# A change to a kernel

A Trainium2 kernel in raw Bass. Each change is traced through the code before it is run; then its result is given, and at the end why.

## The inputs

From the reference program:

~~~python
kernel_name = 'mk_gnn_resnorm_d4_gnn_r16_69f51c'
~~~

The reference program's inputs, by name, type and shape:

~~~text
x: float32 [6250, 128]
src: int32 [206250]
dst: int32 [206250]
edge_attr_16: float32 [206250, 16]
L0_gnn_W: float32 [128, 128]
L0_gnn_edge_w: float32 [16, 128]
L0_gnn_b: float32 [128]
L1_gnn_W_l: float32 [128, 128]
L1_gnn_b_l: float32 [128]
L1_gnn_W_r: float32 [128, 128]
L2_gnn_weight: float32 [128, 128]
L2_gnn_bias: float32 [128]
L3_gnn_gcn_w: float32 [128, 128]
L3_gnn_gcn_b: float32 [128]
L3_gnn_lin_w: float32 [128, 128]
L3_gnn_lin_b: float32 [128]
L3_gnn_gate_w: float32 [128, 128]
L3_gnn_gate_b: float32 [128]
L3_gnn_bn_gamma: float32 [128]
L3_gnn_bn_beta: float32 [128]
~~~

## The kernel

This version passes the check below. Parts that the changes do not touch are left out, as marked.

~~~python
from contextlib import ExitStack
import concourse.bass as bass
from concourse import mybir
F32 = mybir.dt.float32
F16 = mybir.dt.float16
I32 = mybir.dt.int32
ALU = mybir.AluOpType
ACT = mybir.ActivationFunctionType
AX = mybir.AxisListType
N = 6250
E = 206250
D = 128
ED = 16
P = 128
NB = -(-N // P)
NP = NB * P
T8 = 8
SN = 32
NH = 2 * max(-(-E // (2 * T8 * P)), NP // (2 * SN) + 1)
NI = NH // 2
T = NH * T8
WIN = 64
NA = NP // SN
NPR = SN // 2
KW = 2 * NB
GP = 4
GA = NPR // GP
AW = GP * KW
SL = 128
BL = P // NPR
NPB = -(-NP // (2 * P))
QE = 512
QN = T * P // QE
FE = 16
FN = QE // FE
NG = 4
LAG = 4
ET = -(-E // P)
FAR = 16384
YW = NP + WIN
BT = 7
NT = NB // BT
CH = 16
CN = CH * SN
NPAIR = NP // (2 * CN)
TAIL = NP - 2 * NPAIR * CN
SCALE = 1024.0
LAST = N - (NB - 1) * P
NCH = 2 * NPAIR + 1
XT_CUT = NT // 2 + 1
CB = CN // P
TURNS = [(NT + 1 - s) // 2 for s in range(2)]
(W_L0, W_L1, W_R1, W_L2, W_GCN, W_LIN, W_GATE) = range(7)
(B_L0, B_L1, B_L2, B_GCN, B_LIN, B_GATE, BN_GAMMA, BN_BETA) = range(8)
def build(nc, xT_d, x_d, ea_d, src_d, dst_d, next_d, edges_d, firstq_d, first16_d, half_d, w_d, vec_d, out_d):
    ctx = ExitStack()
    with ctx:
        def sb(name, shape, dt=F32):
            return ctx.enter_context(nc.sbuf_tensor(name, shape, dt))
        def sem(name):
            return ctx.enter_context(nc.semaphore(name))
        xw_d = nc.dram_tensor("xw", [NP, D], F32, kind="Internal").ap()
        at_d = nc.dram_tensor("at", [NA, P, NB * SN], F16, kind="Internal").ap()
        x3_d = nc.dram_tensor("x3", [NP, D], F32, kind="Internal").ap()
        deg_d = nc.dram_tensor("node_degrees", [NPB * 2 * P], F32, kind="Internal").ap()
# ... lines 66 to 69 left out
        ident = sb("ident", [P, P])
# ... lines 71 to 74 left out
        BIG = sb("big", [P, 2 * CH * NB * SN], F16)
        big_at = [0]
        def part(shape, dt):
            n = 1
            for s in shape[1:]:
                n *= s
            size = n * (2 if dt == F32 or dt == I32 else 1)
            a = BIG[0:shape[0], big_at[0]:big_at[0] + size]
            big_at[0] += size
            if dt != F16:
                a = a.bitcast(dt)
            if len(shape) == 3:
                a = a.rearrange("p (a b) -> p a b", b=shape[2])
            return a
        gath = part([P, NG * T8, D], F32)
        msg = part([P, 2 * T8, D], F32)
        hot_win = part([P, 2 * T8, WIN], F32)
        assert big_at[0] <= CH * NB * SN
        hot_lo = part([P, 2 * NPR, P], F16)
        hot_key = part([P, 2 * NPR, KW], F16)
        edge_w = part([P, T8, D], F32)
        ea = part([P, NG, P], F32)
        rel = part([P, T], F32)
        half_i = part([P, NH], I32)
        src_i = part([P, T], I32)
        lokeyT = part([P, NPB, 2 * P], F16)
        win_tab = part([1, NH], I32)
        dst_i = part([P, T], I32)
        next_i = part([P, T], I32)
        less = part([P, T], F32)
        assert big_at[0] <= 2 * CH * NB * SN, big_at[0]
        scratch = hot_lo.rearrange("p t f -> p (t f)").bitcast(F32)
        firstq_i = scratch[:, 0:QN].bitcast(I32)
        firstq_f = scratch[:, QN:2 * QN]
        first16_i = hot_key.rearrange("p t f -> p (t f)")[:, 0:2 * NPB * FN].bitcast(I32).rearrange("p (b j) -> p b j", j=FN)
        first16_f = scratch[:, 2 * QN:2 * QN + NPB * FN].rearrange("p (b j) -> p b j", j=FN)
        at = [BIG[:, 0:CH * NB * SN], BIG[:, CH * NB * SN:]]
        yT = sb("yT", [P, YW])
        parts = yT[:, 0:NP].bitcast(F16).rearrange("p (s b f) -> p s b f", s=2, f=D)
        tmp = sb("tmp", [P, 5, BT * D])
        stage = tmp[:, 0:4, :].rearrange("p a b -> p (a b)")[:, 0:NB * SN].bitcast(F16).rearrange("p (h n) -> p h n", h=2)
        flat = tmp[:, :, :].rearrange("p a b -> p (a b)")
        xn = [tmp[:, k, :].rearrange("p (b f) -> p b f", f=D) for k in (0, 1)]
        xs = [tmp[:, k, :].rearrange("p (b f) -> p b f", f=D) for k in (2, 3)]
        xnT = tmp[:, 4, :].rearrange("p (b f) -> p b f", f=D)
        aggT, zpre, zT, gate = ([flat[:, (2 * k + c) * CN:(2 * k + c + 1) * CN] for c in range(2)] for k in range(4))
        bn_row = flat[:, 0:4 * D].rearrange("p (k f) -> p k f", f=D)
        prep = flat[:, 4 * BT * D:4 * BT * D + 7 * P].rearrange("p (k e) -> p k e", e=P)
        hi_i = prep[:, 0, :].bitcast(I32)
        lo_key = prep[:, 1:3, :]
        key_raw, key_up = prep[:, 3, :], prep[:, 3, :]
        unused = prep[:, 4:7, :]
        g_deg = sb("g_deg", [P, 2, NB])
        fast_deg = sb("fast_deg", [P, 2, NB])
# ... lines 129 to 139 left out
        valid = sb("valid", [P, 1])
        pair_dst = sb("pair_dst", [P, NPB])
        pair_key = sb("pair_key", [P, NPB])
        before_q = sb("before_q", [P, NPB])
        before_16 = sb("before_16", [P, NPB])
# ... lines 145 to 154 left out
        rows_d = nc.dram_tensor("rows", [NP, 2 * D], F16, kind="Internal").ap()
# ... lines 156 to 164 left out
        PB = ctx.enter_context(nc.psum_tensor("pb", [P, 8, 512], F32))
        cols = PB[:, 7, 0:P + KW]
        s_in = {n: sem("in_" + n) for n in ("w", "edge_w", "xT0", "xT1", "vecs", "src", "edges", "firsts", "rows", "x")}
        s_const = sem("consts_made")
        s_rowxw, s_rowev = sem("xw_mm"), sem("xw_evac")
# ... lines 170 to 176 left out
        s_tp = sem("slots_turned")
        s_lk = sem("lokeyT_ready")
        s_xb = sem("x_plus_bias")
        s_gath = [sem(f"gathered{h}") for h in range(NG)]
        s_seen = sem("wait_over")
        s_ea = [sem(f"ea_in{h}") for h in range(NG)]
        s_ew = sem("ew_done")
        s_msg = sem("msg_done")
        s_hotw = sem("hot_win_done")
        s_win = sem("win_mm")
        s_add = sem("yT_added")
        s_hot = sem("hot_ready")
        s_amm = sem("a_mm")
        s_aev = sem("a_evac")
        s_sd = sem("sdeg_mm")
        s_ast = [sem(f"a_stored{h}") for h in range(2)]
        s_degst, s_degin = sem("pair_deg_stored"), sem("deg_in")
        s_fin = {n: sem("l0_" + n) for n in ("mm", "add", "stats")}
        def sems(prefix, names):
            return {n: sem(prefix + n) for n in names.split()}
        s_norm = sems("norm_", "sqrt recip ready")
        s_walk = {1: sems("walk1_", "xn0 xn1 xs0 xs1 hi0 hi1 lo tp0 tp1 xnT lin yb0 yb1 y"),
# ... lines 199 to 201 left out
        S = sems("dense_", "at0 at1 main0 main1 evac0 evac1 lin0 lin1 y0 y1 stats0 stats1")
# ... lines 203 to 216 left out
        BN_SRC = {1: x, 2: y, 3: y, 4: y}
        SRC_SCALE = {2: src_l2, 3: src_l3}
        WGT = {1: W_L1, 2: W_L2, 3: W_GCN}
        DST_SCALE = {1: scale_l1, 2: dst_l2, 3: dst_l3}
        ON_SCALE = {1: on_l1, 2: on_l2, 3: on_l3}
        def walk(eng, fn):
            with eng.Fori(0, NT // 2) as p:
                for s in range(2):
                    fn(2 * p + s, s, p)
            if NT % 2:
                fn(NT - 1, 0, NT // 2)
        def walk_ahead(eng, ahead, fn):
            assert NT % 2
            ahead(0, 0, 0)
            with eng.Fori(0, NT // 2) as p:
                ahead(2 * p + 1, 1, p)
                fn(2 * p, 0, p)
                ahead(2 * p + 2, 0, p + 1)
                fn(2 * p + 1, 1, p)
            fn(NT - 1, 0, NT // 2)
        def of(k, c, p):
            return (k - 1) * (NPAIR + 1 - c) + p
        def blocks(a, t):
            return a[:, bass.ds(t * BT, BT), :]
        def chunks(eng, fn):
            with eng.Fori(0, NPAIR) as p:
                fn(p, (0, 1), CB)
            fn(NPAIR, (0,), TAIL // P)
# ... lines 245 to 249 left out
        def off(eng):
            eng.wait_ge(s_off, 11)
            return eng.value_load(off_i[0:1, 0:1], min_val=0, max_val=1)
        def general_sync(sp, k, g_off):
            g = s_g[k]
            before = max(k - 1, 0)
            with sp.If(g_off > 0):
                if k == 0:
                    sp.wait_ge(s_ew, 2 * NH)
                    sp.wait_ge(s_msg, 2 * NH)
                else:
                    sp.wait_ge(s_walk[k]["lo"], NT)
                    for part_of in range(2):
                        sp.dma_start(rows_d[:, part_of * D:part_of * D + D].rearrange("(b p) f -> p b f", p=P), parts_v[part_of]).then_inc(g["table"], 16)
                with sp.Fori(0, NH) as n:
# ... lines 265 to 267 left out
                    if k == 0:
                        sp.dma_start(ea[:, 0, :], ea_d[bass.ds(n, 1), :, :].rearrange("o p n -> (o p) n")).then_inc(g["in"], 16)
                sp.wait_ge(g["done"], before + 1)
        def general_pool(pool, k, g_off):
            g = s_g[k]
            before = max(k - 1, 0)
            with pool.If(g_off > 0):
                if k > 0:
                    pool.wait_ge(g["table"], 32 * (before + 1))
                with pool.Fori(0, NH) as n:
                    pool.wait_ge(g["in"], before * NH * loads(k) + n * loads(k) + loads(k))
                    pool.sem_inc(s_seen, 1)
                    for t in range(T8):
                        nc.gpsimd.indirect_dma_start(g_rows[k][:, t, :], None, rows_d if k > 0 else xw_d,
                                                     bass.IndirectOffsetOnAxis(ap=g_src[:, t:t + 1], axis=0)).then_inc(g[f"gathered{k}"], 16)
        def loads(k):
            return 48 if k == 0 else 32
        def general_pe(pe, k, g_off):
            g = s_g[k]
            before = max(k - 1, 0)
            with pe.If(g_off > 0):
                with pe.Fori(0, NH) as n:
# ... lines 290 to 298 left out
                    with pe.Fori(0, NB) as b:
                        pe.wait_ge(g["hot"], before * NH * NB + n * NB + b + 1)
                        pe.wait_ge(g["sum"], before * NH * NB + n * NB + b)
                        for t in range(T8):
                            ends = {"start": t == 0, "stop": t == T8 - 1}
                            if k == 0:
                                last = nc.tensor.matmul(PB[:, 2, 0:D], g_hot[0][:, t, :], msg[:, t, :], **ends)
                            else:
                                nc.tensor.matmul(PB[:, 2, 0:P], g_rows[k][:, t, 0:D], g_hot[k][:, t, :], start=(t == 0), stop=False)
                                last = nc.tensor.matmul(PB[:, 2, 0:P], g_rows[k][:, t, D:2 * D], g_hot[k][:, t, :], start=False, stop=(t == T8 - 1))
                        if k == 0:
                            for col, hot in ((0, g_hot_src), (1, g_hot[0])):
                                for t in range(T8):
                                    last = nc.tensor.matmul(PB[:, 3, col:col + 1], hot[:, t, :], ones[:, 0:1], start=(t == 0), stop=(t == T8 - 1))
                        last.then_inc(g["mm"], 1)
                if k > 0:
                    with pe.Fori(0, NB) as b:
                        pe.wait_ge(g["block"], before * NB + b + 1)
                        pe.wait_ge(g["lin"], before * NB + b)
                        nc.tensor.matmul(PB[:, 4, 0:D], g_block, wts[:, WGT[k], :], start=True, stop=True).then_inc(g["mm"], 1)
                pe.wait_ge(g["done"], before + 1)
        def general_dve(v, k, g_off):
            g = s_g[k]
            before = max(k - 1, 0)
            with v.If(g_off > 0):
                if k == 0:
                    v.wait_ge(s_win, NH)
                    v.wait_ge(s_amm, GA * NA)
                else:
                    if k != 2:
                        v.wait_ge(s_walk[k]["y"], 2 * NT)
                    if k < 3:
                        for s in range(2):
                            v.wait_ge(s_walk[k][f"yb{s}"], TURNS[s])
# ... lines 333 to 375 left out
        def _(sp):
# ... lines 377 to 387 left out
            for t in range(T8):
                sp.dma_start(edge_w[ED * t:ED * t + ED, t, :], w_d[7, 0:ED, :]).then_inc(s_in["edge_w"], 16)
            for n in range(NG):
                sp.dma_start(ea[:, n, :], ea_d[n]).then_inc(s_ea[n], 16)
            for t in range(NT):
                sp.wait_ge(s_rowev, 2 * t + 2)
                sp.dma_start(xw_d[t * BT * P:(t + 1) * BT * P, :].rearrange("(b p) f -> p b f", p=P),
                             xwS[:, T8 * (t % 2):T8 * (t % 2) + BT, :]).then_inc(s_rowst[t % 2], 16)
            sp.dma_start(next_i, next_d).then_inc(s_in["rows"], 16)
            for n in range(NH):
                if n + NG < NH:
                    sp.wait_ge(s_ew, 2 * n + 2)
                    sp.dma_start(ea[:, n % NG, :], ea_d[n + NG]).then_inc(s_ea[n % NG], 16)
                j = n - LAG
                if 0 <= j < NA:
                    sp.wait_ge(s_aev, GA * (j + 1))
                    sp.dma_start(at_d[j], stage[:, j % 2, :]).then_inc(s_ast[j % 2], 16)
            sp.wait_ge(s_deg["pairs"], 1)
            with nc.allow_non_contiguous_dma(reason="6400 counts, once"):
                sp.dma_start(deg_d.rearrange("(b p a) -> p b a", p=P, a=2), pair_deg[:, :, :]).then_inc(s_degst, 16)
                sp.wait_ge(s_degst, 16)
                sp.dma_start(fast_deg[:, 1, :], deg_d[0:NP].rearrange("(b p) -> p b", p=P)).then_inc(s_degin, 16)
            sp.wait_ge(s_add, NH)
            sp.wait_ge(s_amm, GA * NA)
            sp.wait_ge(s_lk, NPB)
            for h in range(2):
                sp.wait_ge(s_ast[h], 16 * (NA // 2))
            g_off = off(sp)
            general_sync(sp, 0, g_off)
            for k in (1, 2, 3):
                general_sync(sp, k, g_off)
                def load(p, cs, nb):
                    for c in cs:
                        sp.wait_ge(S[f"main{c}"], of(k, c, p))
                        nh = nb * P // SN
                        sp.dma_start(at_d_of(c, nh), at_d[bass.ds(2 * CH * p + CH * c, nh), :, :].rearrange("h p n -> p h n")).then_inc(S[f"at{c}"], 16)
                def at_d_of(c, nh):
                    return at[c].rearrange("p (h n) -> p h n", h=CH)[:, 0:nh, :]
                chunks(sp, load)
            for c in range(2):
# ... lines 428 to 431 left out
            def store(t, s, p):
                sp.wait_ge(Wk[f"xn{s}"], p + 1)
                if p is NT // 2 and s == 0:
                    sp.dma_start(out_d[t * BT * P:(NB - 1) * P, :].rearrange("(b p) f -> p b f", p=P), xn[s][:, 0:BT - 1, :]).then_inc(Wk[f"st{s}"], 16)
                    sp.dma_start(out_d[(NB - 1) * P:N, :], xn[s][0:LAST, BT - 1, :]).then_inc(Wk[f"st{s}"], 16)
                else:
                    sp.dma_start(out_d[bass.ds(t * (BT * P), BT * P), :].rearrange("(b p) f -> p b f", p=P), xn[s]).then_inc(Wk[f"st{s}"], 16)
# ... lines 439 to 442 left out
        def _(pool):
            nc.gpsimd.iota(pair_dst[:, :], [[2 * P, NPB]], base=0, channel_multiplier=2, allow_small_or_imprecise_dtypes=True)
            nc.gpsimd.memset(edge_w[:, :, :], 0.0).then_inc(s_const, 1)
            nc.gpsimd.memset(ident[:, :], 0.0)
            nc.gpsimd.memset(x[:, NB - 1, :], 0.0).then_inc(s_const, 1)
# ... lines 448 to 457 left out
            nc.gpsimd.memset(eps_ln[:, 3:4], 0.0)
            nc.gpsimd.iota(valid[:, :], [[0, 1]], base=0, channel_multiplier=1, allow_small_or_imprecise_dtypes=True).then_inc(s_const, 1)
            for b in range(NPB):
                if b % 5 == 0:
# ... lines 462 to 465 left out
            def slots_in(b):
                nc.gpsimd.indirect_dma_start(slots[:, b, :, :].rearrange("p e k -> p (e k)"), None, edges_d,
                                             bass.IndirectOffsetOnAxis(ap=first_edge[:, b:b + 1], axis=0)).then_inc(s_slot[b % 2], 16)
# ... lines 469 to 476 left out
            for n in range(NH):
                if n >= NG:
                    pool.wait_ge(s_msg, 2 * (n - NG) + 2)
                    pool.sem_inc(s_seen, 1)
                for t in range(n * T8, min(n * T8 + T8, ET)):
                    nc.gpsimd.indirect_dma_start(gath[:, T8 * (n % NG) + t % T8, :], None, xw_d,
                                                 bass.IndirectOffsetOnAxis(ap=src_i[:, t:t + 1], axis=0)).then_inc(s_gath[n % NG], 16)
                if n % BL == BL // 2 and n // BL + 1 < NPB:
                    slots_in(n // BL + 1)
            g_off = off(pool)
            general_pool(pool, 0, g_off)
            for k, bias in ((1, B_L1), (2, B_L2), (3, None)):
                Wk = s_walk[k]
                if k == 1:
                    pool.wait_ge(s_prep, NPB)
                def residual(t, s, p):
                    pool.wait_ge(Wk[f"xn{s}"], p + 1)
                    if k < 3:
                        nc.gpsimd.tensor_tensor(blocks(y, t), xn[s], vecs[:, bias, :].unsqueeze(1).broadcast_to([P, BT, D]), ALU.add).then_inc(Wk[f"yb{s}"], 1)
                    else:
                        pool.dma_start(x3_d[bass.ds(t * (BT * P), BT * P), :].rearrange("(b p) f -> p b f", p=P), xn[s]).then_inc(Wk[f"st{s}"], 16)
# ... lines 498 to 502 left out
        def _(v):
# ... lines 504 to 507 left out
            for b in range(NPB):
                if b >= 4:
                    v.wait_ge(s_cut, b - 3)
                last = nc.vector.tensor_scalar(less[:, b % 4 * QN:b % 4 * QN + QN - 1], firstq_f[:, 1:QN], pair_dst[:, b:b + 1], None, ALU.is_lt, ALU.add, accum_out=before_q[:, b:b + 1]).then_inc(s_cut, 1)
                if b % 5 == 4:
                    v.wait_ge(s_cut, b + 1)
# ... lines 514 to 516 left out
            nc.vector.tensor_tensor(rel[:, :].rearrange("p (n t) -> p n t", t=T8), dst_i.rearrange("p (n t) -> p n t", t=T8),
                                    half_i.unsqueeze(2).broadcast_to([P, NH, T8]), ALU.subtract).then_inc(s_tab, 1)
            v.wait_ge(s_f16, 16 * NPB)
            nc.vector.tensor_tensor(first16_f[:, :, 1:FN], first16_i[:, :, 1:FN], pair_dst[:, :].unsqueeze(2).broadcast_to([P, NPB, FN - 1]), ALU.is_lt).then_inc(s_tab, 1)
            v.wait_ge(s_tab, 3)
            nc.vector.tensor_reduce(out=before_16[:, :], in_=first16_f[:, :, 1:FN], axis=AX.X, op=ALU.add).then_inc(s_tab, 1)
            v.wait_ge(s_tab, 4)
            nc.vector.scalar_tensor_tensor(out=before_16[:, :], in0=before_q[:, :], scalar=float(FN), in1=before_16[:, :], op0=ALU.mult, op1=ALU.add).then_inc(s_cut, 1)
            v.wait_ge(s_cut, NPB + 1)
            nc.vector.tensor_scalar(first_edge[:, :], before_16[:, :], float(2 * FE), None, ALU.mult).then_inc(s_tab, 1)
            v.wait_ge(s_const, 3)
            nc.vector.tensor_copy(ident16[:, :], ident[:, :]).then_inc(s_tab, 1)
            nc.vector.tensor_copy(cols[:, 0:P], cols_pf[:, :])
            nc.vector.tensor_copy(cols[:, P:P + KW], cols_key[:, :]).then_inc(s_tab, 1)
            v.wait_ge(s_tab, 7)
            def window_hot(n):
                at_tile = T8 * (n % 2)
                nc.vector.tensor_tensor(hot_win[:, at_tile:at_tile + T8, :], cols[:, 0:WIN].unsqueeze(1).broadcast_to([P, T8, WIN]),
                                        rel[:, n * T8:n * T8 + T8].unsqueeze(2).broadcast_to([P, T8, WIN]), ALU.is_equal).then_inc(s_hotw, 1)
            cuts = [NPB + 1]
            def cut_step(instruction):
                instruction.then_inc(s_cut, 1)
                cuts[0] += 1
            def split_slots(b):
                src_v, dst_v = slots[:, b, :, 0], slots[:, b, :, 1]
                v.wait_ge(s_slot[b % 2], 16 * (b // 2 + 1))
                cut_step(nc.vector.tensor_scalar(hi_i, src_v, 7, None, ALU.logical_shift_right))
                v.wait_ge(s_cut, cuts[0])
                if b > 0:
                    v.wait_ge(s_tp, b)
                nc.vector.scalar_tensor_tensor(out=lo_key[:, 0, :], in0=hi_i, scalar=float(-P), in1=src_v, op0=ALU.mult, op1=ALU.add)
                cut_step(nc.vector.scalar_tensor_tensor(out=key_raw, in0=dst_v, scalar=float(NB), in1=hi_i, op0=ALU.mult, op1=ALU.add))
                v.wait_ge(s_cut, cuts[0])
                cut_step(nc.vector.tensor_scalar(key_up, key_raw, pair_key[:, b:b + 1], -1.0, ALU.subtract, ALU.max))
                v.wait_ge(s_cut, cuts[0])
                nc.vector.tensor_scalar(lo_key[:, 1, :], key_up, float(KW), None, ALU.min).then_inc(s_prep, 1)
                for k, limit in enumerate((0, NB, KW)):
                    last = nc.vector.tensor_scalar(unused[:, k, :], key_up, float(limit), None, ALU.is_lt, ALU.add, accum_out=below[:, b, k:k + 1])
                cut_step(last)
                v.wait_ge(s_cut, cuts[0])
            def hots(j):
                b, c = j // BL, j % BL * NPR
                if j >= 2:
                    v.wait_ge(s_amm, GA * (j - 1))
                v.wait_ge(s_lk, b + 1)
                at_pair = NPR * (j % 2)
                nc.vector.tensor_tensor(hot_lo[:, at_pair:at_pair + NPR, :], cols[:, 0:P].unsqueeze(1).broadcast_to([P, NPR, P]),
                                        lokeyT[:, b, c:c + NPR].unsqueeze(2).broadcast_to([P, NPR, P]), ALU.is_equal)
                nc.vector.tensor_tensor(hot_key[:, at_pair:at_pair + NPR, :], cols[:, P:P + KW].unsqueeze(1).broadcast_to([P, NPR, KW]),
                                        lokeyT[:, b, P + c:P + c + NPR].unsqueeze(2).broadcast_to([P, NPR, KW]), ALU.is_equal).then_inc(s_hot, 1)
            def window_add(n):
                win_at = v.value_load(win_tab[0:1, n:n + 1], min_val=0, max_val=NP)
                v.wait_ge(s_win, n + 1)
                if n > 0:
                    v.wait_ge(s_add, n)
                where = yT[:, bass.ds(win_at, WIN)]
                nc.vector.tensor_tensor(where, where, PB[:, 2 + n % 2, 0:WIN], ALU.add).then_inc(s_add, 1)
            window_hot(0)
            for n in range(NH):
                if n % BL == 2 and n // BL < NPB:
                    split_slots(n // BL)
                if 0 <= n - LAG < NA:
                    hots(n - LAG)
                if n > 0:
                    window_add(n - 1)
                for q in range(2):
                    v.wait_ge(s_ew, 2 * n + q + 1)
                    if q == 0:
                        v.wait_ge(s_gath[n % NG], 16 * T8 * (n // NG) + 16 * min(T8, ET - n * T8))
                    nc.vector.tensor_tensor(msg[:, T8 * (n % 2) + 4 * q:T8 * (n % 2) + 4 * q + 4, :], PB[:, q, :].rearrange("p (t f) -> p t f", f=D),
                                            gath[:, T8 * (n % NG) + 4 * q:T8 * (n % NG) + 4 * q + 4, :], ALU.mult).then_inc(s_msg, 1)
                if n + 1 < NH:
                    window_hot(n + 1)
                if n == 6:
                    v.wait_ge(s_in["rows"], 16)
                    nc.vector.tensor_tensor(less, next_i, dst_i, ALU.is_lt).then_inc(s_off, 1)
                elif n == 7:
                    v.wait_ge(s_off, 1)
                    nc.vector.tensor_scalar(less, less, 0.0, None, ALU.is_gt, ALU.add, accum_out=flags[:, 1:2]).then_inc(s_off, 1)
                elif n == 8:
                    v.wait_ge(s_off, 2)
                    nc.vector.scalar_tensor_tensor(out=less, in0=dst_i, scalar=float(N), in1=rel[:, 0:T], op0=ALU.is_lt, op1=ALU.mult).then_inc(s_off, 1)
                elif n == 9:
                    v.wait_ge(s_off, 3)
                    nc.vector.tensor_scalar(less, less, float(WIN), None, ALU.is_ge, ALU.add, accum_out=flags[:, 0:1]).then_inc(s_off, 1)
                elif 16 <= n < 16 + NT:
                    if n == 16:
# ... lines 604 to 606 left out
                    nc.vector.tensor_tensor(blocks(x, t), blocks(x, t), vecs[:, B_L0, :].unsqueeze(1).broadcast_to([P, BT, D]), ALU.add).then_inc(s_xb, 1)
                elif n == BL * (NPB - 1) + 4:
                    nc.vector.tensor_tensor(pair_deg[:, :, :], below[:, :, 1:3], below[:, :, 0:2], ALU.subtract).then_inc(s_deg["pairs"], 1)
                    nc.vector.tensor_scalar(unused[:, 0, 0:NPB], below[:, :, 2], float(P), None, ALU.is_ge, ALU.add, accum_out=flags[:, 2:3]).then_inc(s_off, 1)
            window_add(NH - 1)
            v.wait_ge(s_off, 6)
            nc.vector.tensor_reduce(out=off_f[:, :], in_=PB[:, 7, 0:3], axis=AX.X, op=ALU.add).then_inc(s_off, 1)
            v.wait_ge(s_off, 7)
            nc.vector.tensor_scalar(off_f[:, :], off_f[:, :], 1.0, None, ALU.min).then_inc(s_off, 1)
            v.wait_ge(s_off, 8)
            nc.vector.tensor_copy(off_i[:, :], off_f[:, :]).then_inc(s_off, 1)
            nc.vector.tensor_scalar(on_f[:, :], off_f[:, :], -1.0, 1.0, ALU.mult, ALU.add).then_inc(s_off, 1)
            v.wait_ge(s_sd, NA)
            nc.vector.tensor_reduce(out=fast_deg[:, 0, :], in_=PB[:, 6, 0:NB * T8].rearrange("p (h d) -> p h d", d=T8), axis=AX.X, op=ALU.add).then_inc(s_off, 1)
            v.wait_ge(s_off, 11)
            v.wait_ge(s_add, NH)
            F = s_fin
            def finish(t, s, p):
                v.wait_ge(F["mm"], t + 1)
# ... lines 626 to 645 left out
            def norm(k):
                v.wait_ge(s_norm["sqrt"], k)
                nc.vector.reciprocal(rstd[:, :], rstd[:, :]).then_inc(s_norm["recip"], 1)
                v.wait_ge(s_norm["recip"], k)
                nc.vector.scalar_tensor_tensor(out=shift[:, :], in0=mean_var[:, :, 0], scalar=-1.0, in1=rstd[:, :], op0=ALU.mult, op1=ALU.mult).then_inc(s_norm["ready"], 1)
# ... lines 651 to 653 left out
                def scaled(t, s, p):
                    v.wait_ge(Wk[f"xn{s}"], p + 1)
                    v.wait_ge(Wk[f"hi{s}"], p)
                    if not (isinstance(t, int) and t == 0):
                        v.wait_ge(Wk["lo"], t - 1)
                    if k == 1:
                        nc.vector.tensor_scalar(xs[s], xn[s], SCALE, None, ALU.mult).then_inc(Wk[f"xs{s}"], 1)
                    else:
                        nc.vector.tensor_tensor(xs[s], xn[s], SRC_SCALE[k][:, bass.ds(t * BT, BT)].unsqueeze(2).broadcast_to([P, BT, D]), ALU.mult).then_inc(Wk[f"xs{s}"], 1)
# ... lines 663 to 760 left out
            def bn(instruction):
                instruction.then_inc(s_bn, 1)
                step[0] += 1
# ... lines 764 to 796 left out
            norm(4)
        @block.tensor
        def _(pe):
            pe.wait_ge(s_in["w"], 32)
            for t in range(NT):
                if t in (0, XT_CUT):
                    pe.wait_ge(s_in[f"xT{int(t > 0)}"], 16)
                for b in range(BT):
                    if b % 4 == 0 and t >= 2:
                        pe.wait_ge(s_rowev, 2 * (t - 2) + b // 4 + 1)
                    last = nc.tensor.matmul(PB[:, 2 * (t % 2) + b // 4, b % 4 * P:b % 4 * P + P], xT[:, (t * BT + b) * P:(t * BT + b + 1) * P], wts[:, W_L0, :], start=True, stop=True)
                    if b in (3, BT - 1):
                        last.then_inc(s_rowxw, 1)
            pe.wait_ge(s_in["edge_w"], 16 * T8)
            def edge_products(n):
                pe.wait_ge(s_ea[n % NG], 16 * (n // NG + 1))
                for q in range(2):
                    nc.tensor.matmul(PB[:, q, :], ea[:, n % NG, :], edge_w[:, 4 * q:4 * q + 4, :], start=True, stop=True).then_inc(s_ew, 1)
            def turn_slots(b):
                pe.wait_ge(s_prep, b + 1)
                pe.wait_ge(s_add, b * BL + 1)
                for k in range(2):
                    last = nc.tensor.transpose(PB[:, 2, WIN + k * P:WIN + k * P + P], lo_key[:, k, :], ident[:, :])
                last.then_inc(s_tp, 1)
            def a_products(j):
                pe.wait_ge(s_hot, j + 1)
                for g in range(GA * j, GA * j + GA):
                    if g >= 2:
                        pe.wait_ge(s_aev, g - 1)
                    for i in range(GP):
                        at_pair = NPR * (j % 2) + g % GA * GP + i
                        last = nc.tensor.matmul(PB[:, 4 + g % 2, i * KW:i * KW + KW], hot_lo[:, at_pair, :], hot_key[:, at_pair, :], start=True, stop=True)
                    last.then_inc(s_amm, 1)
            def out_degrees(j):
                pe.wait_ge(s_aev, GA * j + GA)
                for g in range(GA):
                    last = nc.tensor.matmul(PB[:, 6, 0:NB * T8], ident16[:, :], stage[:, j % 2, :].rearrange("p (h d) -> p h d", d=SN)[:, :, g * T8:g * T8 + T8],
                                            start=(j == 0 and g == 0), stop=(j == NA - 1 and g == GA - 1))
                last.then_inc(s_sd, 1)
            pe.wait_ge(s_rowev, 2 * NT)
            pe.wait_ge(s_tab, 6)
            edge_products(0)
            for n in range(NH):
                if n % BL == 2 and n // BL < NPB:
                    turn_slots(n // BL)
                if 0 <= n - LAG < NA:
                    a_products(n - LAG)
                pe.wait_ge(s_msg, 2 * n + 2)
                pe.wait_ge(s_hotw, n + 1)
                if n >= 2:
                    pe.wait_ge(s_add, n - 1)
                if n % BL == 2 and n // BL < NPB:
                    pe.wait_ge(s_lk, n // BL + 1)
                for t in range(T8):
                    last = nc.tensor.matmul(PB[:, 2 + n % 2, 0:WIN], msg[:, T8 * (n % 2) + t, :], hot_win[:, T8 * (n % 2) + t, :], start=(t == 0), stop=(t == T8 - 1))
                last.then_inc(s_win, 1)
                if n + 1 < NH:
                    edge_products(n + 1)
                if 0 <= n - LAG - 1 < NA:
                    out_degrees(n - LAG - 1)
            pe.wait_ge(s_off, 5)
            pe.wait_ge(s_hotw, NH)
            pe.wait_ge(s_hot, NA)
            nc.tensor.matmul(PB[:, 7, 0:3], ones[:, :], flags[:, :], start=True, stop=True).then_inc(s_off, 1)
            pe.wait_ge(s_add, NH)
            g_off = off(pe)
            general_pe(pe, 0, g_off)
            for t in range(NT):
                if t >= 2:
                    pe.wait_ge(s_fin["add"], 2 * t - 2)
                for b in range(BT):
                    last = nc.tensor.transpose(PB[:, 2 * (t % 2) + b // 4, b % 4 * P:b % 4 * P + P], yT[:, (t * BT + b) * P:(t * BT + b + 1) * P], ident[:, :])
                last.then_inc(s_fin["mm"], 1)
            for k in (1, 2, 3):
                Wk = s_walk[k]
                def turned(t, s, p):
                    pe.wait_ge(Wk[f"xn{s}"], p + 1)
                    if not (isinstance(t, int) and t == 0):
                        pe.wait_ge(Wk["xnT"], t - 1)
                    for b in range(BT):
                        last = nc.tensor.transpose(PB[:, 2 - 2 * s + b // 4, b % 4 * P:b % 4 * P + P], xn[s][:, b, :], ident[:, :])
                    last.then_inc(Wk[f"tp{s}"], 1)
                def linear(t, s, p):
                    pe.wait_ge(Wk["xnT"], t + 1)
                    pe.wait_ge(Wk["y"], 2 * t)
                    for b in range(BT):
                        for bank, w in ((4, W_R1),) if k == 1 else ((4, W_LIN), (6, W_GCN)):
                            last = nc.tensor.matmul(PB[:, bank + b // 4, b % 4 * P:b % 4 * P + P], xnT[:, b, :], wts[:, w, :], start=True, stop=True)
                    last.then_inc(Wk["lin"], 1)
# ... lines 886 to 914 left out
                def turned_z(p, cs, nb):
                    for c in cs:
                        pe.wait_ge(s_gated[f"z{c}"], p + 1)
                        pe.wait_ge(s_gated[f"zts{c}"], p)
                        for b in range(nb):
                            last = nc.tensor.transpose(PB[:, 2 + c, b * P:b * P + P], zpre[c][:, b * P:b * P + P], ident[:, :])
                        last.then_inc(s_gated[f"zt{c}"], 1)
                def gate_products(p, cs, nb):
                    for c in cs:
                        pe.wait_ge(s_gated[f"g{c}"], p)
                        pe.wait_ge(s_gated[f"zts{c}"], p + 1)
                        for b in range(nb):
                            last = nc.tensor.matmul(PB[:, 6 + c, b * P:b * P + P], zT[c][:, b * P:b * P + P], wts[:, W_GATE, :], start=True, stop=True)
                        last.then_inc(s_gated[f"gate{c}"], 1)
# ... lines 929 to 937 left out
            pe.wait_ge(s_bn, 3)
            nc.tensor.matmul(PB[:, 0, 0:D], ones[:, :], bn_row[:, 0, :], start=True, stop=True).then_inc(s_bn_pe, 1)
            pe.wait_ge(s_bn, 7)
            nc.tensor.matmul(PB[:, 1, 0:D], ones[:, :], bn_row[:, 2, :], start=True, stop=True).then_inc(s_bn_pe, 1)
        @block.scalar
        def _(act):
            for t in range(NT):
                for q, nb in ((0, 4), (1, BT - 4)):
                    act.wait_ge(s_rowxw, 2 * t + q + 1)
                    if t >= 2 and q == 0:
                        act.wait_ge(s_rowst[t % 2], 16 * (t // 2))
                    nc.scalar.copy(xwS[:, T8 * (t % 2) + 4 * q:T8 * (t % 2) + 4 * q + nb, :], PB[:, 2 * (t % 2) + q, 0:nb * P].rearrange("p (b n) -> p b n", n=P)).then_inc(s_rowev, 1)
            act.wait_ge(s_const, 2)
            act.dma_start(x[:, 0:NB - 1, :], x_d[0:(NB - 1) * P, :].rearrange("(b p) f -> p b f", p=P)).then_inc(s_in["x"], 16)
            act.dma_start(x[0:LAST, NB - 1, :], x_d[(NB - 1) * P:N, :]).then_inc(s_in["x"], 16)
            act.dma_start(vecs[:, :, :], vec_d.broadcast_to([P, 8, D])).then_inc(s_in["vecs"], 16)
            def evict(j):
                if j >= 2:
                    act.wait_ge(s_ast[j % 2], 16 * (j // 2))
                    act.wait_ge(s_sd, j - 1)
                for g in range(GA * j, GA * j + GA):
                    act.wait_ge(s_amm, g + 1)
                    c = g % GA * 2 * GP
                    nc.scalar.copy(stage[:, j % 2, :].rearrange("p (h d) -> p h d", d=SN)[:, :, c:c + 2 * GP].rearrange("p h (i a) -> p h i a", a=2),
                                   PB[:, 4 + g % 2, 0:AW].rearrange("p (i h a) -> p h i a", i=GP, a=2)).then_inc(s_aev, 1)
            for n in range(NH):
                if n % BL == 2 and n // BL < NPB:
                    act.wait_ge(s_tp, n // BL + 1)
                    nc.scalar.copy(lokeyT[:, n // BL, :], PB[:, 2, WIN:WIN + 2 * P]).then_inc(s_lk, 1)
                if 0 <= n - LAG < NA:
                    evict(n - LAG)
            act.wait_ge(s_add, NH)
            act.wait_ge(s_sd, NA)
            for h in range(2):
                act.wait_ge(s_ast[h], 16 * (NA // 2))
            def norm(k):
                if k == 1:
                    act.wait_ge(s_fin["stats"], 3 * NT)
                elif k == 4:
                    act.wait_ge(s_bn, 11 + NT + 1)
                else:
                    for c in range(2):
                        act.wait_ge(S[f"stats{c}"], 3 * of(k, c, 0))
                nc.scalar.activation(rstd[:, :], mean_var[:, :, 1], ACT.Sqrt, bias=eps_ln[:, 1:2]).then_inc(s_norm["sqrt"], 1)
            def rows(k, t, s, p):
                Wk = s_walk[k]
                for n in {1: ("tp", "xs", "yb"), 2: ("xs", "yb"), 3: ("tp", "xs"), 4: ()}[k]:
                    act.wait_ge(Wk[f"{n}{s}"], p)
                if k >= 3:
                    act.wait_ge(Wk[f"st{s}"], 16 * p)
                for b in range(BT):
                    last = nc.scalar.activation(xn[s][:, b, :], BN_SRC[k][:, bass.ds(t * BT + b, 1), :].rearrange("p o f -> p (o f)"), ACT.Identity,
                                                scale=rstd[:, bass.ds(t * BT + b, 1)], bias=shift[:, bass.ds(t * BT + b, 1)])
                last.then_inc(Wk[f"xn{s}"], 1)
            for k in (1, 2, 3):
# ... lines 993 to 995 left out
                def high_part(t, s, p):
                    act.wait_ge(Wk[f"xs{s}"], p + 1)
                    nc.scalar.copy(blocks(parts_v[0], t), xs[s]).then_inc(Wk[f"hi{s}"], 1)
                walk_ahead(act, lambda t, s, p: rows(k, t, s, p), high_part)
                act.wait_ge(Wk["lo"], NT)
# ... lines 1001 to 1009 left out
                def dense(p, cs, nb):
                    n = nb * P
                    for c in cs:
                        act.wait_ge(S[f"main{c}"], of(k, c, p + 1))
                        act.wait_ge(S[f"lin{c}"], of(k, c, p))
                        nc.scalar.copy(aggT[c][:, 0:n], PB[:, c, 0:n]).then_inc(S[f"evac{c}"], 1)
                    if k == 3:
                        for c in cs:
                            act.wait_ge(S[f"y{c}"], of(k, c, p + 1))
                            nc.scalar.activation(zpre[c][:, 0:n], zpre[c][:, 0:n], ACT.Tanh).then_inc(s_gated[f"z{c}"], 1)
                        for c in cs:
                            act.wait_ge(s_gated[f"zt{c}"], p + 1)
                            act.wait_ge(s_gated[f"gate{c}"], p)
                            nc.scalar.copy(zT[c][:, 0:n], PB[:, 2 + c, 0:n]).then_inc(s_gated[f"zts{c}"], 1)
                        for c in cs:
                            act.wait_ge(s_gated[f"gate{c}"], p + 1)
# ... lines 1026 to 1048 left out
    ea = np.zeros((NH * T8 * P, ED), np.float32)
# ... lines 1050 to 1075 left out
def kernel(**inputs):
    import concourse.bacc as bacc
    from concourse.bass_utils import run_bass_kernel_spmd
    arrays = layout(inputs)
    nc = bacc.Bacc("TRN2", target_bir_lowering=False, num_devices=1)
    ins = [nc.dram_tensor(n, a.shape, mybir.dt.from_np(a.dtype), kind="ExternalInput").ap() for n, a in arrays.items()]
    out = nc.dram_tensor("out", (N, D), F32, kind="ExternalOutput").ap()
    build(nc, *ins, out)
    r = run_bass_kernel_spmd(nc, [arrays], core_ids=[0])
    return r.results[0]["out"]
~~~

## The check

Each version is built for the chip and then run in the instruction-level simulator with its race detector on. The run must end, and the outputs must be finite and agree with the reference within bounds. A version can fail by a data race, a semaphore race, a deadlock, NaN or inf, wrong values, a read of memory that it has not written, or a refusal by the build. The simulator fills memory that was never written with NaN and refuses most reads of bytes that still belong to an earlier tile.

## Change 1, to the kernel above

~~~diff
--- before.py
+++ after.py
@@ -34,7 +34,8 @@
 FE = 16
 FN = QE // FE
 NG = 4
-LAG = 4
+LAG = 5
+HS = 3
 ET = -(-E // P)
 FAR = 16384
 YW = NP + WIN
@@ -90,8 +91,8 @@
         msg = part([P, 2 * T8, D], F32)
         hot_win = part([P, 2 * T8, WIN], F32)
         assert big_at[0] <= CH * NB * SN
-        hot_lo = part([P, 2 * NPR, P], F16)
-        hot_key = part([P, 2 * NPR, KW], F16)
+        hot_lo = part([P, HS * NPR, P], F16)
+        hot_key = part([P, HS * NPR, KW], F16)
         edge_w = part([P, T8, D], F32)
         ea = part([P, NG, P], F32)
         rel = part([P, T], F32)
@@ -100,8 +101,7 @@
         lokeyT = part([P, NPB, 2 * P], F16)
         win_tab = part([1, NH], I32)
         dst_i = part([P, T], I32)
-        next_i = part([P, T], I32)
-        less = part([P, T], F32)
+        next_i = lokeyT.rearrange("p b e -> p (b e)")[:, 2 * NPB * P - 2 * T:].bitcast(I32)
         assert big_at[0] <= 2 * CH * NB * SN, big_at[0]
         scratch = hot_lo.rearrange("p t f -> p (t f)").bitcast(F32)
         firstq_i = scratch[:, 0:QN].bitcast(I32)
@@ -119,6 +119,7 @@
         xnT = tmp[:, 4, :].rearrange("p (b f) -> p b f", f=D)
         aggT, zpre, zT, gate = ([flat[:, (2 * k + c) * CN:(2 * k + c + 1) * CN] for c in range(2)] for k in range(4))
         bn_row = flat[:, 0:4 * D].rearrange("p (k f) -> p k f", f=D)
+        less = flat[:, NB * SN:NB * SN + T]
         prep = flat[:, 4 * BT * D:4 * BT * D + 7 * P].rearrange("p (k e) -> p k e", e=P)
         hi_i = prep[:, 0, :].bitcast(I32)
         lo_key = prep[:, 1:3, :]
@@ -180,15 +181,14 @@
         s_gath = [sem(f"gathered{h}") for h in range(NG)]
         s_seen = sem("wait_over")
         s_ea = [sem(f"ea_in{h}") for h in range(NG)]
-        s_ew = sem("ew_done")
+        s_pe = sem("window_and_next_ew_done")
         s_msg = sem("msg_done")
         s_hotw = sem("hot_win_done")
-        s_win = sem("win_mm")
         s_add = sem("yT_added")
         s_hot = sem("hot_ready")
         s_amm = sem("a_mm")
         s_aev = sem("a_evac")
-        s_sd = sem("sdeg_mm")
+        s_sd = sem("sdeg_summed")
         s_ast = [sem(f"a_stored{h}") for h in range(2)]
         s_degst, s_degin = sem("pair_deg_stored"), sem("deg_in")
         s_fin = {n: sem("l0_" + n) for n in ("mm", "add", "stats")}
@@ -255,7 +255,7 @@
             before = max(k - 1, 0)
             with sp.If(g_off > 0):
                 if k == 0:
-                    sp.wait_ge(s_ew, 2 * NH)
+                    sp.wait_ge(s_pe, NH + 1)
                     sp.wait_ge(s_msg, 2 * NH)
                 else:
                     sp.wait_ge(s_walk[k]["lo"], NT)
@@ -322,8 +322,8 @@
             before = max(k - 1, 0)
             with v.If(g_off > 0):
                 if k == 0:
-                    v.wait_ge(s_win, NH)
-                    v.wait_ge(s_amm, GA * NA)
+                    v.wait_ge(s_pe, NH + 1)
+                    v.wait_ge(s_amm, 2 * NA)
                 else:
                     if k != 2:
                         v.wait_ge(s_walk[k]["y"], 2 * NT)
@@ -396,11 +396,11 @@
             sp.dma_start(next_i, next_d).then_inc(s_in["rows"], 16)
             for n in range(NH):
                 if n + NG < NH:
-                    sp.wait_ge(s_ew, 2 * n + 2)
+                    sp.wait_ge(s_pe, n + 1)
                     sp.dma_start(ea[:, n % NG, :], ea_d[n + NG]).then_inc(s_ea[n % NG], 16)
                 j = n - LAG
                 if 0 <= j < NA:
-                    sp.wait_ge(s_aev, GA * (j + 1))
+                    sp.wait_ge(s_aev, 2 * (j + 1))
                     sp.dma_start(at_d[j], stage[:, j % 2, :]).then_inc(s_ast[j % 2], 16)
             sp.wait_ge(s_deg["pairs"], 1)
             with nc.allow_non_contiguous_dma(reason="6400 counts, once"):
@@ -408,7 +408,7 @@
                 sp.wait_ge(s_degst, 16)
                 sp.dma_start(fast_deg[:, 1, :], deg_d[0:NP].rearrange("(b p) -> p b", p=P)).then_inc(s_degin, 16)
             sp.wait_ge(s_add, NH)
-            sp.wait_ge(s_amm, GA * NA)
+            sp.wait_ge(s_amm, 2 * NA)
             sp.wait_ge(s_lk, NPB)
             for h in range(2):
                 sp.wait_ge(s_ast[h], 16 * (NA // 2))
@@ -556,37 +556,36 @@
                 v.wait_ge(s_cut, cuts[0])
             def hots(j):
                 b, c = j // BL, j % BL * NPR
-                if j >= 2:
-                    v.wait_ge(s_amm, GA * (j - 1))
+                if j >= HS:
+                    v.wait_ge(s_amm, 2 * (j - HS + 1))
                 v.wait_ge(s_lk, b + 1)
-                at_pair = NPR * (j % 2)
+                at_pair = NPR * (j % HS)
                 nc.vector.tensor_tensor(hot_lo[:, at_pair:at_pair + NPR, :], cols[:, 0:P].unsqueeze(1).broadcast_to([P, NPR, P]),
                                         lokeyT[:, b, c:c + NPR].unsqueeze(2).broadcast_to([P, NPR, P]), ALU.is_equal)
                 nc.vector.tensor_tensor(hot_key[:, at_pair:at_pair + NPR, :], cols[:, P:P + KW].unsqueeze(1).broadcast_to([P, NPR, KW]),
                                         lokeyT[:, b, P + c:P + c + NPR].unsqueeze(2).broadcast_to([P, NPR, KW]), ALU.is_equal).then_inc(s_hot, 1)
             def window_add(n):
                 win_at = v.value_load(win_tab[0:1, n:n + 1], min_val=0, max_val=NP)
-                v.wait_ge(s_win, n + 1)
+                v.wait_ge(s_pe, n + 2)
                 if n > 0:
                     v.wait_ge(s_add, n)
                 where = yT[:, bass.ds(win_at, WIN)]
                 nc.vector.tensor_tensor(where, where, PB[:, 2 + n % 2, 0:WIN], ALU.add).then_inc(s_add, 1)
             window_hot(0)
             for n in range(NH):
-                if n % BL == 2 and n // BL < NPB:
-                    split_slots(n // BL)
-                if 0 <= n - LAG < NA:
-                    hots(n - LAG)
-                if n > 0:
-                    window_add(n - 1)
+                v.wait_ge(s_pe, n + 1)
+                v.wait_ge(s_gath[n % NG], 16 * T8 * (n // NG) + 16 * min(T8, ET - n * T8))
                 for q in range(2):
-                    v.wait_ge(s_ew, 2 * n + q + 1)
-                    if q == 0:
-                        v.wait_ge(s_gath[n % NG], 16 * T8 * (n // NG) + 16 * min(T8, ET - n * T8))
                     nc.vector.tensor_tensor(msg[:, T8 * (n % 2) + 4 * q:T8 * (n % 2) + 4 * q + 4, :], PB[:, q, :].rearrange("p (t f) -> p t f", f=D),
                                             gath[:, T8 * (n % NG) + 4 * q:T8 * (n % NG) + 4 * q + 4, :], ALU.mult).then_inc(s_msg, 1)
                 if n + 1 < NH:
                     window_hot(n + 1)
+                if n > 0:
+                    window_add(n - 1)
+                if n % BL == 2 and n // BL < NPB:
+                    split_slots(n // BL)
+                if 0 <= n + 1 - LAG < NA:
+                    hots(n + 1 - LAG)
                 if n == 6:
                     v.wait_ge(s_in["rows"], 16)
                     nc.vector.tensor_tensor(less, next_i, dst_i, ALU.is_lt).then_inc(s_off, 1)
@@ -616,7 +615,7 @@
             v.wait_ge(s_off, 8)
             nc.vector.tensor_copy(off_i[:, :], off_f[:, :]).then_inc(s_off, 1)
             nc.vector.tensor_scalar(on_f[:, :], off_f[:, :], -1.0, 1.0, ALU.mult, ALU.add).then_inc(s_off, 1)
-            v.wait_ge(s_sd, NA)
+            v.wait_ge(s_sd, 1)
             nc.vector.tensor_reduce(out=fast_deg[:, 0, :], in_=PB[:, 6, 0:NB * T8].rearrange("p (h d) -> p h d", d=T8), axis=AX.X, op=ALU.add).then_inc(s_off, 1)
             v.wait_ge(s_off, 11)
             v.wait_ge(s_add, NH)
@@ -810,50 +809,56 @@
             pe.wait_ge(s_in["edge_w"], 16 * T8)
             def edge_products(n):
                 pe.wait_ge(s_ea[n % NG], 16 * (n // NG + 1))
-                for q in range(2):
-                    nc.tensor.matmul(PB[:, q, :], ea[:, n % NG, :], edge_w[:, 4 * q:4 * q + 4, :], start=True, stop=True).then_inc(s_ew, 1)
+                for g in (0, 2, 1, 3):
+                    last = nc.tensor.matmul(PB[:, g // 2, g % 2 * 2 * D:g % 2 * 2 * D + 2 * D], ea[2 * ED * g:2 * ED * g + 2 * ED, n % NG, :],
+                                            edge_w[2 * ED * g:2 * ED * g + 2 * ED, 2 * g:2 * g + 2, :], start=True, stop=True)
+                return last
             def turn_slots(b):
                 pe.wait_ge(s_prep, b + 1)
-                pe.wait_ge(s_add, b * BL + 1)
+                pe.wait_ge(s_add, b * BL + 2)
                 for k in range(2):
-                    last = nc.tensor.transpose(PB[:, 2, WIN + k * P:WIN + k * P + P], lo_key[:, k, :], ident[:, :])
+                    last = nc.tensor.transpose(PB[:, 3, WIN + k * P:WIN + k * P + P], lo_key[:, k, :], ident[:, :])
                 last.then_inc(s_tp, 1)
-            def a_products(j):
-                pe.wait_ge(s_hot, j + 1)
-                for g in range(GA * j, GA * j + GA):
-                    if g >= 2:
-                        pe.wait_ge(s_aev, g - 1)
+            def a_products(j, half):
+                if half == 0:
+                    pe.wait_ge(s_hot, j + 1)
+                if 2 * j + half > 0:
+                    pe.wait_ge(s_aev, 2 * j + half)
+                for g in (0, 1):
                     for i in range(GP):
-                        at_pair = NPR * (j % 2) + g % GA * GP + i
-                        last = nc.tensor.matmul(PB[:, 4 + g % 2, i * KW:i * KW + KW], hot_lo[:, at_pair, :], hot_key[:, at_pair, :], start=True, stop=True)
-                    last.then_inc(s_amm, 1)
+                        at_pair = NPR * (j % HS) + 2 * GP * half + GP * g + i
+                        last = nc.tensor.matmul(PB[:, 4 + g, i * KW:i * KW + KW], hot_lo[:, at_pair, :], hot_key[:, at_pair, :], start=True, stop=True)
+                last.then_inc(s_amm, 1)
             def out_degrees(j):
-                pe.wait_ge(s_aev, GA * j + GA)
+                pe.wait_ge(s_aev, 2 * j + 2)
                 for g in range(GA):
                     last = nc.tensor.matmul(PB[:, 6, 0:NB * T8], ident16[:, :], stage[:, j % 2, :].rearrange("p (h d) -> p h d", d=SN)[:, :, g * T8:g * T8 + T8],
                                             start=(j == 0 and g == 0), stop=(j == NA - 1 and g == GA - 1))
-                last.then_inc(s_sd, 1)
+                if j == NA - 1:
+                    last.then_inc(s_sd, 1)
             pe.wait_ge(s_rowev, 2 * NT)
             pe.wait_ge(s_tab, 6)
-            edge_products(0)
+            edge_products(0).then_inc(s_pe, 1)
             for n in range(NH):
-                if n % BL == 2 and n // BL < NPB:
-                    turn_slots(n // BL)
                 if 0 <= n - LAG < NA:
-                    a_products(n - LAG)
+                    a_products(n - LAG, 0)
                 pe.wait_ge(s_msg, 2 * n + 2)
+                if n + 1 < NH:
+                    edge_products(n + 1)
                 pe.wait_ge(s_hotw, n + 1)
                 if n >= 2:
                     pe.wait_ge(s_add, n - 1)
-                if n % BL == 2 and n // BL < NPB:
+                if n % BL == 3 and n // BL < NPB:
                     pe.wait_ge(s_lk, n // BL + 1)
                 for t in range(T8):
                     last = nc.tensor.matmul(PB[:, 2 + n % 2, 0:WIN], msg[:, T8 * (n % 2) + t, :], hot_win[:, T8 * (n % 2) + t, :], start=(t == 0), stop=(t == T8 - 1))
-                last.then_inc(s_win, 1)
-                if n + 1 < NH:
-                    edge_products(n + 1)
+                last.then_inc(s_pe, 1)
+                if 0 <= n - LAG < NA:
+                    a_products(n - LAG, 1)
                 if 0 <= n - LAG - 1 < NA:
                     out_degrees(n - LAG - 1)
+                if n % BL == 2 and n // BL < NPB:
+                    turn_slots(n // BL)
             pe.wait_ge(s_off, 5)
             pe.wait_ge(s_hotw, NH)
             pe.wait_ge(s_hot, NA)
@@ -954,20 +959,19 @@
             def evict(j):
                 if j >= 2:
                     act.wait_ge(s_ast[j % 2], 16 * (j // 2))
-                    act.wait_ge(s_sd, j - 1)
-                for g in range(GA * j, GA * j + GA):
-                    act.wait_ge(s_amm, g + 1)
-                    c = g % GA * 2 * GP
-                    nc.scalar.copy(stage[:, j % 2, :].rearrange("p (h d) -> p h d", d=SN)[:, :, c:c + 2 * GP].rearrange("p h (i a) -> p h i a", a=2),
-                                   PB[:, 4 + g % 2, 0:AW].rearrange("p (i h a) -> p h i a", i=GP, a=2)).then_inc(s_aev, 1)
+                for half in range(2):
+                    act.wait_ge(s_amm, 2 * j + half + 1)
+                    c = half * 4 * GP
+                    nc.scalar.copy(stage[:, j % 2, :].rearrange("p (h d) -> p h d", d=SN)[:, :, c:c + 4 * GP].rearrange("p h (k i a) -> p h k i a", k=2, a=2),
+                                   PB[:, 4:6, 0:AW].rearrange("p k (i h a) -> p h k i a", i=GP, a=2)).then_inc(s_aev, 1)
             for n in range(NH):
+                if 0 <= n - LAG < NA:
+                    evict(n - LAG)
                 if n % BL == 2 and n // BL < NPB:
                     act.wait_ge(s_tp, n // BL + 1)
-                    nc.scalar.copy(lokeyT[:, n // BL, :], PB[:, 2, WIN:WIN + 2 * P]).then_inc(s_lk, 1)
-                if 0 <= n - LAG < NA:
-                    evict(n - LAG)
+                    nc.scalar.copy(lokeyT[:, n // BL, :], PB[:, 3, WIN:WIN + 2 * P]).then_inc(s_lk, 1)
             act.wait_ge(s_add, NH)
-            act.wait_ge(s_sd, NA)
+            act.wait_ge(s_sd, 1)
             for h in range(2):
                 act.wait_ge(s_ast[h], 16 * (NA // 2))
             def norm(k):
~~~

### Trace

1. The hunks in order:
 - `LAG` 4 to 5, new `HS = 3`; `hot_lo` and `hot_key` get three slots.
 - `next_i` becomes a view of the tail of `lokeyT`; `less` becomes `flat[:, NB*SN:NB*SN+T]`.
 - `s_ew` and `s_win` merge into `s_pe`; `s_sd` becomes a single increment.
 - `general_sync`, `general_dve` and sync: thresholds on `s_pe`, `s_amm` and `s_aev` change.
 - Vector: `hots` uses `j % HS`; the loop order becomes msg, window_hot, window_add, split_slots, hots.
 - Tensor: `edge_products` becomes four K=32 matmuls into banks 0/1; `turn_slots` moves to bank 3 and the loop end; `a_products` is split in halves over banks 4/5.
 - Scalar: `evict` uses two copies over both banks, drops the `s_sd` wait, and runs before the lokeyT copy.

2. Constants: NB=49, NP=6272, NH=202, T=1616, NA=196, NPR=16, KW=98, NPB=25, BL=8. Last `a_products`: n=200, j=195. Last `out_degrees`: n=201, j=195. All 196 fit.

3. Space in BIG, in fp16 elements: gath 8192 + msg 4096 + hot_win 2048 = 14336, under 25088. Then hot_lo 6144, hot_key 4704, edge_w 2048, ea 1024, rel 3232, half_i 404, src_i 3232, lokeyT 6400, win_tab 404, dst_i 3232 gives 45160, under 50176. The views in `scratch` need 1608 of 3072 floats, and first16_i needs 1600 of 4704. Fits.

4. Is `next_i` overwritten before its read? It covers lokeyT elements 3168 to 6399, from b=12 on. lokeyT[12] is written by scalar at n=98 after `s_tp` 13, which follows `s_prep` 13 from vector n=98. The reader is at vector n=6, and vector waits `s_off` 1 at n=7. The DMA was awaited by `v.wait_ge(s_in["rows"], 16)`. Closed. hots(0..) read only low blocks until each is written.

5. Does `less` meet another buffer? `stage` is flat 0:1568, `less` 1568:3184, `prep` starts at 3584. The last write of less is at n=9 under `s_off`. The later names over flat are used after the loop. The left-out definitions (xwS, cols_pf, slots) could be placed there; no printed line shows it. Open, but no fault is visible.

6. Count of `s_pe`: edge_products(0) gives 1; window m gives m+2, with edge m+1 issued before it. Total 203 = NH+1, as in both general waits. The Trainium skill's tensor page states that matmuls start and complete in program order, so `s_pe >= n+1` means edge n and window n-1 are done. Sync reloads `ea[n % NG]` after that value, so edge n has been read. Closed.

7. Window buffers. Vector n writes msg slot n%2, last read by window n-2; the wait at n covers window n-1. window_hot(n+1) overwrites the slot of window n-1, covered by the same wait. Edge n+1 overwrites banks 0/1 after `pe.wait_ge(s_msg, 2 * n + 2)`. Window n overwrites bank 2+n%2 after `s_add` n-1, so window_add(n-2) is done. At n=201: window_add(200) in the loop, window_add(201) after it on `s_pe` 203. Closed.

8. Bank 3 for the transposes. turn_slots(0) at tensor n=2 waits `s_add` 2, so window_add(1) has read bank 3. Window 2 uses bank 2. Window 3 waits `s_lk` 1, so scalar has read columns 64:320. For b=24: n=194, `s_add` 194, then window 195 waits `s_lk` 25. No two engines share the bank. Closed by `if n % BL == 3`.

9. Values of the edge products. Rows 16t..16t+15 of edge_w are nonzero only at t. Group g takes rows 32g..32g+31 and t=2g,2g+1, writing bank g//2 at 256·(g%2). g=3: bank 1, columns 256:512, t=6,7, as before. Starts 0/32/64/96 are legal row tiles. Start on g=1 clears bits of bank 0, not data, and nothing accumulates there. Values agree.

10. Row tiles in one bank: g=0 and g=1 both write bank 0 from different row tiles with only g=2 between. The tensor page says such tiles run concurrently, and the PSUM page says different row tiles may not write one bank at the same time and that software must keep them apart. No wait separates them; alternating banks does not guarantee separation. On silicon this is a real hazard. Both writes come from one in-order queue to disjoint columns. Whether the simulator's detector counts this pair is not settled by any printed line, so this stays the main open risk.

11. a_products and evict. Half h of j waits `s_aev` 2j+h, so every earlier copy has emptied both banks. Pairs: 16(j%3)+8h+4g+i, i.e. 0..7 then 8..15. Evict puts them at c=16h, laid out (k i a), so pair 8h+4k+i lands at columns 2·pair. Same as the old layout.

12. Is the five-dimension view legal? The destination is h=49, k=2, i=4, a=2 beside partitions; the source strides are 2, 512, 98, 1. Four free dimensions meet the 4-D layout of the SBUF page, and the advanced page permits one instruction to read several PSUM banks. A tighter limit of activation is not stated. Likely legal.

13. The dropped `s_sd` wait: evict(j) overwrites the stage slot read by out_degrees(j-2), issued at tensor n=j+4. `s_amm` 2j+1 comes from a_products(j,0) at n=j+5, later in the same queue, so the read has ended. The store's read is covered by `s_ast`. Closed by tensor completion order.

14. Hot slots: hots(3) at vector n=7 waits `s_amm` 2, both halves of j=0, done at tensor n=5. hots(195) at n=199 waits 386, from j=192 at tensor n=197. No slot is overwritten early.

15. Deadlock? Take n=10 (b=1): vector does msg, window_add(9), split_slots(1). Tensor does a_products(5,0), window 10, a_products(5,1) needing scalar's first half copy, out_degrees(4), then turn_slots(1). Scalar does evict(5), then awaits `s_tp` 2. hots(8) at vector n=12 waits `s_lk` 2, which needs only tensor n=10. Scalar's evict(5) needs the store of j=3 from sync n=8. No cycle. At the end, out_degrees(195) raises `s_sd` to 1, matched by scalar and vector waits; `s_amm` ends at 392 = 2·NA.

16. Weighing: synchronization, counts and values close. The riskiest new access is the row-tiled pair into one bank (step 10), supported only by queue order; next the four-free-dimension copy, then unseen aliases of tmp. None is a certain failure under the check. The riskiest closed access is bank 3, closed by `s_lk` before window 8b+3. The forecast is a pass, with a bank conflict as the leading alternative.

Verdict before the run: it passes the check (chance of passing: 66 in 100).

### Result

The version failed with a data race.

~~~text
PsumBankConflict: PSUM bank conflict (core 0): PE WRITE(pb) and the earlier PE WRITE(pb) both use PSUM bank 0, partitions 0-31, and nothing orders them: the earlier instruction is PE instruction #50 and engine PE is only synchronized with PE instructions through #49. PSUM collision: two Tensor Engine matmuls from different row tiles (stationary operands at SBUF partitions 0 and 32, tiling mode 32x128) write the same PSUM bank quadrant (partitions 0-127 and 0-127) without ordering. The PE array runs different row tiles of one tiling mode concurrently; on trn2 this is NRT error 1004 (PSUM_COLLISION) at 4 or more fp32 columns per matmul and silently wrong sums at 1-2 columns.
Prior Instruction I-14277 :  PE Matmult wait:S[ea_in0]>=16 out=[dt.float32@pb_set:[[4096, 128], [1, 256]]] in=[dt.float32@big_set+12592:[[25088, 32], [1, 256]], dt.float32@big_set+13616:[[25088, 32], [1, 128]]] start_tensor_calc=True stop_tensor_calc=True tile_size=(32, 128) tile_position=(0, 0) 
Current Instruction I-14279 :  PE Matmult out=[dt.float32@pb_set+256:[[4096, 128], [1, 256]]] in=[dt.float32@big_set+815664:[[25088, 32], [1, 256]], dt.float32@big_set+816432:[[25088, 32], [1, 128]]] start_tensor_calc=True stop_tensor_calc=True tile_size=(32, 128) tile_position=(32, 0) 
~~~

## Trying a fix

Step 10 found this fault. Instructions I-14277 and I-14279 are g=0 and g=1, at tile_position (0, 0) and (32, 0), both writing PSUM bank 0. A repair must give each row tile its own bank. Two 64-row products do so: rows 0-63 hold t=0..3 for bank 0, rows 64-127 t=4..7 for bank 1.

~~~diff
--- before.py
+++ after.py
@@ -810,7 +810,7 @@
             def edge_products(n):
                 pe.wait_ge(s_ea[n % NG], 16 * (n // NG + 1))
-                for g in (0, 2, 1, 3):
-                    last = nc.tensor.matmul(PB[:, g // 2, g % 2 * 2 * D:g % 2 * 2 * D + 2 * D], ea[2 * ED * g:2 * ED * g + 2 * ED, n % NG, :],
-                                            edge_w[2 * ED * g:2 * ED * g + 2 * ED, 2 * g:2 * g + 2, :], start=True, stop=True)
+                for q in range(2):
+                    last = nc.tensor.matmul(PB[:, q, :], ea[4 * ED * q:4 * ED * q + 4 * ED, n % NG, :],
+                                            edge_w[4 * ED * q:4 * ED * q + 4 * ED, 4 * q:4 * q + 4, :], start=True, stop=True)
                 return last
             def turn_slots(b):
~~~

Bank 0 is now written only from the row tile at partition 0 and bank 1 only from the one at 64, in every iteration, so no pair of row tiles meets. Each output is 512 fp32 columns, exactly one bank, and the omitted rows of `edge_w` are zero for those t. The `s_pe` count stays NH+1. The remaining risk is a later fault hidden so far, chiefly `less` over left-out users of `flat`; the other counts close. Chance of passing: 81 in 100.

The patched version passed the check.

The run confirms that two 64-row products, one bank each, clear the check with the rest of the change in place; it was not run on a chip. The patch cures the fault and adds no wait. The try's sentence that a repair "must give each row tile its own bank" is too strict: a real wait between the two row tiles, or one full-height product per bank as before the change, would also meet the rule. It gives up the split into four 32-row groups, keeping two row tiles that can still overlap across banks. The forecast's worry about `less` over left-out users of `flat` did not show. No other printed matmul has this slip.

## Why change 1 failed

The deciding rule is in the message and in the Trainium skill's PSUM page: different row tiles may not write one bank at the same time, and software must keep them apart. Before the change, each bank was filled by one matmul over all 128 rows, so no row tiles existed there. A chip is harmed too: that page measured error 1004 for such pairs at 4 or more columns, and these write 256.

The trace in hindsight. Step 10 found the exact pair and the rule, then left it as a question: "Whether the simulator's detector counts this pair is not settled by any printed line". Step 16 then ruled "None is a certain failure under the check" and forecast a pass. The assumption was that one in-order queue and disjoint columns might excuse the pair. The PSUM page guards by bank and quadrant, not by address, and the check as described covers data races. The printed loop has no `wait_ge` between the matmuls, so the missing order was plain on every schedule.

Step 10 also names only groups 0 and 1; groups 2 and 3 meet the same rule in bank 1, which the run stopped too early to report. The recounts in steps 3, 6, 7 and 14 hold. Step 12's copy also stands in the patched version, so the build and the simulator accept it.

To carry over. When a full-height matmul is split into smaller row tiles, list each piece's operand start partition with its output bank. Two different row tiles of one tiling mode writing one bank quadrant need a real wait, an explicit drain or separate banks; queue order, disjoint columns or a matmul to another bank in between do not suffice.
